# A change to a kernel

A Trainium2 kernel in raw Bass. Each change is traced through the code before it is run; then its result is given, and at the end why.

## The kernel

This version passes the check below.

~~~python
from contextlib import ExitStack
import numpy as np
import concourse.bass as bass
from concourse import mybir
F32 = mybir.dt.float32
F32R = mybir.dt.float32r
I32 = mybir.dt.int32
ALU = mybir.AluOpType
ACT = mybir.ActivationFunctionType
P = 128
FIELDS = 26
VECS = FIELDS + 1
SLOT = 32
PER_MM = P // SLOT
QS = P // PER_MM
TILES_PER_CHUNK = 2
FGROUP = 4
LOOKED_UP = [2, 3, 7, 9, 10, 18]
GROUPS = [[0, 4, 8, 12], [1, 6, 11, 16], [5, 13, 21], [14, 20, 26], [15, 17, 19], [22, 23, 24, 25]]
GATHERED = [f for group in GROUPS for f in group if f < FIELDS]
assert sorted(GATHERED + LOOKED_UP) == list(range(FIELDS))
BANK = 512
PAIRS = FIELDS * VECS // 2
FIRST_PAIR = [f * (f - 1) // 2 for f in range(VECS)]
GRAM_M = P - SLOT + FIELDS
GRAM_Q = 8
def dlrm_tower(nc, x, ids, lookup_ids, tables, w1, b1, w2, b2, w3, y):
    B, D = x.shape
    T = B // P
    CHUNKS = T // TILES_PER_CHUNK
    H1, H2 = w1.shape[1], w2.shape[1]
    M1, M2 = H1 // P, H2 // P
    NCOL = TILES_PER_CHUNK * P
    SQ = TILES_PER_CHUNK * QS
    PAIR_CHUNKS = [(c, min(P, PAIRS - c)) for c in range(0, PAIRS, P)]
    K1 = len(PAIR_CHUNKS) + 1
    ROWS = tables[LOOKED_UP[0]].shape[0]
    KT = -(-ROWS // P)
    KP = ROWS // KT
    assert all(tables[f].shape[0] == ROWS == KT * KP for f in LOOKED_UP)
    NL = len(LOOKED_UP)
    ONEHOTS = NL // 2
    assert NL == 2 * ONEHOTS
    x_v = x.rearrange("(p t) d -> p t d", t=T)
    ids_v = ids.rearrange("(p t) f -> p t f", t=T)
    y_v = y.rearrange("(p t) o -> p (t o)", t=T)
    with ExitStack() as ctx:
        def sb(name, shape, dt=F32):
            return ctx.enter_context(nc.sbuf_tensor(name, shape, dt))
        def ps(name, shape):
            return ctx.enter_context(nc.psum_tensor(name, shape, F32))
        def sem(name):
            return ctx.enter_context(nc.semaphore(name))
        idx = [sb(f"idx{s}", [P, FIELDS], I32) for s in range(2)]
        rows = [sb(f"rows{s}", [P, len(GATHERED) + 1, D]) for s in range(2)]
        place = {f: n for n, f in enumerate(GATHERED + [FIELDS])}
        vecs = sb("vecs", [P, TILES_PER_CHUNK, QS, PER_MM, SLOT])
        staged = [sb(f"staged{b}", [P, KT * D]) for b in range(2)]
        table_hi = sb("table_hi", [KP, NL, KT, D], F32R)
        table_lo = sb("table_lo", [KP, NL, KT, D], F32R)
        row_no_i = sb("row_no_i", [KP, KT], I32)
        row_no = sb("row_no", [KP, KT])
        ids_bc = [sb(f"ids_bc{h}", [KP, ONEHOTS, NCOL], I32) for h in range(2)]
        onehot = sb("onehot", [KP, ONEHOTS, KT, NCOL], F32R)
        gram = sb("gram", [P, FIELDS, TILES_PER_CHUNK, QS])
        inter = sb("inter", [P, TILES_PER_CHUNK, FIRST_PAIR[-1] + SLOT])
        pairs_hi = sb("pairs_hi", [P, len(PAIR_CHUNKS), NCOL], F32R)
        pairs_lo = sb("pairs_lo", [P, len(PAIR_CHUNKS), NCOL], F32R)
        dense_next = sb("dense_next", [P, NCOL])
        dense_hi = sb("dense_hi", [P, NCOL], F32R)
        dense_lo = sb("dense_lo", [P, NCOL], F32R)
        hid1 = [sb(f"hid1_{b}", [P, NCOL]) for b in range(2)]
        hid1_hi = sb("hid1_hi", [P, M1, NCOL], F32R)
        hid1_lo = sb("hid1_lo", [P, M1, NCOL], F32R)
        hid2 = sb("hid2", [P, M2, NCOL])
        w1_hi = sb("w1_hi", [P, K1, H1], F32R)
        w1_lo = sb("w1_lo", [P, K1, H1], F32R)
        w2_hi = sb("w2_hi", [P, M1, H2], F32R)
        w2_lo = sb("w2_lo", [P, M1, H2], F32R)
        w3_sb = sb("w3_sb", [P, M2])
        b1_sb = sb("b1_sb", [P, M1])
        b2_sb = sb("b2_sb", [P, M2])
        y_sb = sb("y_sb", [P, T])
        ident = sb("ident", [P, P])
        tr_ps = [ps(f"tr_ps{b}", [P, FGROUP, P]) for b in range(2)]
        gram_ps = [ps(f"gram_ps{b}", [P, 2, BANK]) for b in range(2)]
        tower_ps = [ps(f"tower_ps{b}", [P, BANK]) for b in range(2)]
        weights_loaded = sem("weights_loaded")
        staged_loaded = [sem(f"staged_loaded{b}") for b in range(2)]
        staged_hi = sem("staged_hi")
        staged_split = sem("staged_split")
        hi_ready = sem("hi_ready")
        hid1_split = sem("hid1_split")
        row_no_done = sem("row_no_done")
        row_no_ready = sem("row_no_ready")
        ids_bc_loaded = [sem(f"ids_bc_loaded{h}") for h in range(2)]
        onehot_ready = [sem(f"onehot_ready{n}") for n in range(ONEHOTS)]
        idx_loaded = [sem(f"idx_loaded{s}") for s in range(2)]
        rows_loaded = [[sem(f"rows_loaded{s}_{g}") for g in range(len(GROUPS))] for s in range(2)]
        dense_loaded = [sem(f"dense_loaded{s}") for s in range(2)]
        ident_zeroed = sem("ident_zeroed")
        ident_ready = sem("ident_ready")
        pads_ready = sem("pads_ready")
        samples_up = [sem(f"samples_up{s}") for s in range(TILES_PER_CHUNK)]
        dense_ready = sem("dense_ready")
        tr_ready = sem("tr_ready")
        tr_evac = [sem(f"tr_evac{b}") for b in range(2)]
        gram_ready = sem("gram_ready")
        gram_evac = [sem(f"gram_evac{b}") for b in range(2)]
        tower_ready = sem("tower_ready")
        tower_evac = [sem(f"tower_evac{b}") for b in range(2)]
        y_stored = sem("y_stored")
        pool_gate = sem("pool_gate")
        pe_gate = sem("pe_gate")
        NG = len(GROUPS)
        TRS = NL + TILES_PER_CHUNK * NG
        DENSE_USE = NL + [FIELDS in group for group in GROUPS].index(True)
        assert NG % 2 == 0
        TR_USES = TRS // 2
        GR = QS // GRAM_Q
        GRS = TILES_PER_CHUNK * GR
        SPLITS = 1 + len(PAIR_CHUNKS)
        C1, C2 = 10, 16
        rows_of = lambda s: [("rows", s, g) for g in range(NG)]
        grams_of = lambda s: [("gram", s, r) for r in range(GR)]
        samples_of = lambda s: [("samples", s, f) for f in range(1, VECS)]
        pairs = [("pairs", c) for c in range(len(PAIR_CHUNKS))]
        layer1s, layer2s = [("layer1", m) for m in range(M1)], [("layer2", m) for m in range(M2)]
        layer3s = [("layer3", s) for s in range(TILES_PER_CHUNK)]
        def between(a, b):
            out, used = [], 0
            for n, step in enumerate(a):
                out.append(step)
                until = len(b) * (n + 1) // len(a)
                out += b[used:until]
                used = until
            return out
        TOWER = samples_of(1) + pairs + layer1s + layer2s + layer3s
        onehots_of = lambda h: [("onehots", h, o, k) for o in range(ONEHOTS) for k in range(KT)]
        lookups = [("lookup", n) for n in range(NL)]
        ROUND = (rows_of(0) + between(grams_of(0), samples_of(1)) + rows_of(1) + pairs
                 + between(between(grams_of(1), layer1s), between(onehots_of(0), samples_of(0)[:C1]))
                 + [("dense",)] + samples_of(0)[C1:C2]
                 + between(between(lookups[:ONEHOTS], layer2s + layer3s), onehots_of(1))
                 + lookups[ONEHOTS:] + samples_of(0)[C2:])
        N_P = len(PAIR_CHUNKS)
        AT_P = 0
        AT_1 = AT_P + N_P
        AT_2 = AT_1 + M1
        AT_3 = AT_2 + M2
        USES = AT_3 + 1
        assert USES % 2 == 0 and TRS % 2 == 0 and GRS % 2 == 0
        def chunks_of_w1(c, n):
            return [(w1_hi[0:n, c, :], w1_lo[0:n, c, :], w1[c * P:c * P + n, :])]
        pair_rows = [chunks_of_w1(c, size)[0] for c, (at, size) in enumerate(PAIR_CHUNKS)]
        dense_rows = (w1_hi[:, K1 - 1, :], w1_lo[:, K1 - 1, :], w1[PAIRS:PAIRS + D, :])
        LOADS = [[(table_hi[:, n].rearrange("p k d -> p (k d)"), table_lo[:, n].rearrange("p k d -> p (k d)"),
                   tables[f].rearrange("(p k) d -> p (k d)", k=KT))] for n, f in enumerate(LOOKED_UP)]
        w1_parts = pair_rows + [dense_rows]
        LOADS += [w1_parts[c:c + 2] for c in range(0, K1, 2)]
        LOADS += [[(w2_hi[:, c, :], w2_lo[:, c, :], w2[c * P:(c + 1) * P, :]) for c in range(M1)]]
        def staged_at(load):
            at = 0
            for hi, lo, src in LOADS[load]:
                rows_, cols = src.shape
                yield staged[load % 2][0:rows_, at:at + cols], hi, lo, src
                at += cols
        def staged_count(load):
            return 16 * sum(len(LOADS[n]) for n in range(load % 2, load + 1, 2))
        def gathered(g, chunks):
            return 16 * len([f for f in GROUPS[g] if f < FIELDS]) * chunks
        def transposed(s, chunks):
            return TRS * (chunks - 1) + NL + (s + 1) * NG
        def lookup_out(n):
            return tr_ps[n % 2][:, 0:TILES_PER_CHUNK, :]
        block = ctx.enter_context(nc.Block())
        @block.sync
        def _(sp):
            def load_ids_bc(h, chunk):
                sp.dma_start(ids_bc[h][:], lookup_ids[h * ONEHOTS:(h + 1) * ONEHOTS, bass.ds(chunk * NCOL, NCOL)]
                             .unsqueeze(0).to_broadcast([KP, ONEHOTS, NCOL])).then_inc(ids_bc_loaded[h], 16)
            def load_next_ids_bc(h, chunk):
                sp.wait_ge(onehot_ready[ONEHOTS - 1], 2 * chunk - 1 + h)
                load_ids_bc(h, chunk)
            def load_tiles(i, first=False):
                for s in range(TILES_PER_CHUNK):
                    t = bass.ds(i * TILES_PER_CHUNK + s, 1)
                    if not first:
                        sp.wait_ge(tr_ready, transposed(s, i))
                    sp.dma_start(idx[s][:], ids_v[:, t, :].rearrange("p a f -> p (a f)")).then_inc(idx_loaded[s], 16)
                    sp.dma_start(rows[s][:, place[FIELDS], :],
                                 x_v[:, t, :].rearrange("p a d -> p (a d)")).then_inc(dense_loaded[s], 16)
            load_tiles(0, first=True)
            load_ids_bc(0, 0)
            for n in range(len(LOADS)):
                if n >= 2:
                    sp.wait_ge(staged_split, n - 1)
                for dst, _, _, src in staged_at(n):
                    sp.dma_start(dst, src).then_inc(staged_loaded[n % 2], 16)
                if n == 1:
                    load_ids_bc(1, 0)
                if n == NL:
                    load_next_ids_bc(0, 1)
            with sp.Fori(1, CHUNKS - 1) as i:
                load_next_ids_bc(1, i)
                load_tiles(i)
                load_next_ids_bc(0, i + 1)
            load_next_ids_bc(1, CHUNKS - 1)
            load_tiles(CHUNKS - 1)
            for b in range(2):
                sp.wait_ge(tower_evac[b], CHUNKS * USES // 2 + 1)
            sp.dma_start(y_v, y_sb[:]).then_inc(y_stored, 16)
            sp.wait_ge(y_stored, 16)
        @block.gpsimd
        def _(pool):
            pool.memset(ident[:], 0.0).then_inc(ident_zeroed, 1)
            pool.wait_ge(ident_zeroed, 1)
            pool.affine_select(out=ident[:], in_=ident[:], compare_op=ALU.not_equal, fill=1.0, base=0,
                               pattern=[[-1, P]], channel_multiplier=1).then_inc(ident_ready, 1)
            pool.iota(row_no_i[:], pattern=[[1, KT]], base=0, channel_multiplier=KT).then_inc(row_no_done, 1)
            for s in range(2):
                pool.memset(vecs[:, s, :, :, VECS:SLOT], 0.0).then_inc(pads_ready, 1)
            pool.wait_ge(pads_ready, TILES_PER_CHUNK)
            pool.memset(gram[P - SLOT:P, :, :, :], 0.0).then_inc(pads_ready, 1)
            def gather_tile(i, s, first=False):
                if not first:
                    pool.wait_ge(tr_ready, transposed(s, i))
                pool.wait_ge(idx_loaded[s], 16 * i + 16)
                pool.sem_inc(pool_gate)
                for g, group in enumerate(GROUPS):
                    for f in group:
                        if f < FIELDS:
                            pool.indirect_dma_start(
                                out=rows[s][:, place[f], :], out_offset=None, in_=tables[f][:, :],
                                in_offset=bass.IndirectOffsetOnAxis(ap=idx[s][:, f:f + 1], axis=0),
                            ).then_inc(rows_loaded[s][g], 16)
            for s in range(TILES_PER_CHUNK):
                gather_tile(0, s, first=True)
            with pool.Fori(1, CHUNKS) as i:
                for s in range(TILES_PER_CHUNK):
                    gather_tile(i, s)
        @block.tensor
        def _(pe):
            pe.wait_ge(ident_ready, 1)
            def look_up(i, n, first=False):
                pe.wait_ge(tr_evac[n % 2], TR_USES * i + n // 2 + 1)
                pe.wait_ge(onehot_ready[n % ONEHOTS], 2 * i + n // ONEHOTS + 1)
                if first:
                    pe.wait_ge(staged_split, n + 1)
                products = [(part, k) for part in (table_hi, table_lo) for k in range(KT)]
                for part, k in products:
                    last = nc.tensor.matmul(lookup_out(n), part[:, n, k, :], onehot[:, n % ONEHOTS, k, :],
                                            start=(part, k) == products[0], stop=(part, k) == products[-1])
                last.then_inc(tr_ready, 1)
            def transpose_rows(i, s, g):
                group = GROUPS[g]
                n = NL + s * NG + g
                pe.wait_ge(rows_loaded[s][g], gathered(g, i + 1))
                if FIELDS in group:
                    pe.wait_ge(dense_loaded[s], 16 * (i + 1))
                pe.wait_ge(tr_evac[n % 2], TR_USES * i + n // 2 + 1)
                for k, f in enumerate(group):
                    last = nc.tensor.transpose(tr_ps[n % 2][:, k, :], rows[s][:, place[f], :], ident[:])
                last.then_inc(tr_ready, 1)
            def gram_products(i, s, r):
                if r == 0:
                    for b in range(2):
                        pe.wait_ge(tr_evac[b], TR_USES * i + (NL + (s + 1) * NG + 1 - b) // 2 + 1)
                n = s * GR + r
                pe.wait_ge(gram_evac[n % 2], 2 * (GRS // 2 * i + n // 2 + 1))
                for k in range(GRAM_Q):
                    q = r * GRAM_Q + k
                    o = gram_ps[n % 2][0:GRAM_M, k // 4, (k % 4) * PER_MM * FIELDS:(k % 4 + 1) * PER_MM * FIELDS]
                    last = nc.tensor.matmul(o, vecs[:, s, q, :, :].rearrange("p j f -> p (j f)")[:, 0:GRAM_M],
                                            vecs[:, s, q, :, 1:VECS], start=True, stop=True)
                last.then_inc(gram_ready, 1)
            def tower_bank(i, n):
                pe.wait_ge(tower_evac[n % 2], USES // 2 * i + n // 2 + 1)
                return tower_ps[n % 2]
            def tower_evacuated(i, n):
                for b in range(2):
                    pe.wait_ge(tower_evac[b], USES // 2 * i + (n + 1 - b) // 2 + 1)
            def pairs_up(i, c):
                if c == 0:
                    for up in samples_up:
                        pe.wait_ge(up, FIELDS * (i + 1) + 1)
                at, size = PAIR_CHUNKS[c]
                o = tower_bank(i, AT_P + c)
                for s in range(TILES_PER_CHUNK):
                    last = nc.tensor.transpose(o[0:size, s * P:(s + 1) * P], inter[:, s, at:at + size], ident[:])
                last.then_inc(tower_ready, 1)
            def products(out, terms):
                for n, (w, x) in enumerate(terms):
                    last = nc.tensor.matmul(out, w, x, start=n == 0, stop=n == len(terms) - 1)
                last.then_inc(tower_ready, 1)
            def layer1(i, m):
                if m == 0:
                    pe.wait_ge(dense_ready, i + 1)
                    tower_evacuated(i, AT_1)
                o = tower_bank(i, AT_1 + m)
                terms = []
                for c, (at, size) in enumerate(PAIR_CHUNKS + [(PAIRS, D)]):
                    w_hi, w_lo = (w[0:size, c, m * P:(m + 1) * P] for w in (w1_hi, w1_lo))
                    x_hi, x_lo = ((pairs_hi[0:size, c, :], pairs_lo[0:size, c, :]) if at < PAIRS
                                  else (dense_hi[:], dense_lo[:]))
                    terms += [(w_hi, x_hi), (w_hi, x_lo), (w_lo, x_hi)]
                products(o[:, 0:NCOL], terms)
            def layer2(i, m):
                if m == 0:
                    pe.wait_ge(hid1_split, M1 * (i + 1) + 2)
                o = tower_bank(i, AT_2 + m)
                terms = []
                for c in range(M1):
                    w_hi, w_lo = (w[:, c, m * P:(m + 1) * P] for w in (w2_hi, w2_lo))
                    terms += [(w_hi, hid1_hi[:, c, :]), (w_hi, hid1_lo[:, c, :]), (w_lo, hid1_hi[:, c, :])]
                products(o[:, 0:NCOL], terms)
            def layer3(i, s):
                if s == 0:
                    tower_evacuated(i, AT_3)
                o = tower_bank(i, AT_3)
                for c in range(M2):
                    last = nc.tensor.matmul(o[:, s:s + 1], hid2[:, c, s * P:(s + 1) * P], w3_sb[:, c:c + 1],
                                            start=c == 0, stop=c == M2 - 1)
                if s == TILES_PER_CHUNK - 1:
                    last.then_inc(tower_ready, 1)
            tower = {"pairs": pairs_up, "layer1": layer1, "layer2": layer2, "layer3": layer3}
            def chunk(i, first=False, last=False):
                for stage, *at in ROUND:
                    if stage == "rows":
                        transpose_rows(i, *at)
                    elif stage == "gram":
                        gram_products(i, *at)
                    elif stage in tower and not first:
                        tower[stage](i - 1, *at)
                    elif stage == "lookup" and not last:
                        look_up(i + 1, *at)
            for n in range(NL):
                look_up(0, n, first=True)
            chunk(0, first=True)
            pe.wait_ge(staged_split, len(LOADS))
            pe.wait_ge(weights_loaded, 16 * 3)
            with pe.Fori(1, CHUNKS - 1) as i:
                chunk(i)
            chunk(CHUNKS - 1, last=True)
            for stage, *at in TOWER:
                if stage in tower:
                    tower[stage](CHUNKS - 1, *at)
        def evacuate(eng, copy, relu, mine, quads, make_onehots=None, subtract=None):
            act_too = subtract is None
            assert act_too == (mine == DENSE_USE % 2)
            def split_load(load):
                parts = list(staged_at(load))
                if act_too:
                    eng.wait_ge(staged_loaded[load % 2], staged_count(load))
                    for whole, hi, lo, _ in parts:
                        last = copy(hi, whole)
                    last.then_inc(staged_hi, 1)
                else:
                    eng.wait_ge(staged_hi, load + 1)
                    for whole, hi, lo, _ in parts:
                        last = subtract(lo, whole, hi)
                    last.then_inc(staged_split, 1)
            def evac_lookup(i, n):
                if act_too:
                    eng.wait_ge(tr_ready, TRS * i + n + 1)
                    out = vecs[:, :, :, :, LOOKED_UP[n]].rearrange("p s q j -> p s j q")
                    src = lookup_out(n).rearrange("p s (j q) -> p s j q", j=PER_MM)
                    copy(out, src).then_inc(tr_evac[n % 2], 1)
            def evac_rows(i, s, g):
                group = GROUPS[g]
                n = NL + s * NG + g
                if n % 2 != mine:
                    return
                step = group[1] - group[0]
                eng.wait_ge(tr_ready, TRS * i + n + 1)
                out = vecs[:, s, :, :, group[0]:group[-1] + 1:step].rearrange("p q j f -> p f j q")
                src = tr_ps[mine][:, 0:len(group), :].rearrange("p f (j q) -> p f j q", j=PER_MM)
                if group[-1] == FIELDS:
                    copy(dense_next[:, s * P:(s + 1) * P], tr_ps[mine][:, len(group) - 1, :])
                copy(out, src).then_inc(tr_evac[mine], 1)
            def evac_gram(i, s, r, first):
                n = s * GR + r
                eng.wait_ge(gram_ready, GRS * i + n + 1)
                if r == 0 and not first:
                    eng.wait_ge(samples_up[s], FIELDS * i + 1)
                for j in quads:
                    quad = slice(j * SLOT, min((j + 1) * SLOT, GRAM_M))
                    src = gram_ps[n % 2][quad, :, 0:4 * PER_MM * FIELDS].rearrange(
                        "p b (k j f) -> p b k j f", k=4, j=PER_MM)[:, :, :, j, :]
                    out = gram[quad, :, s, r * GRAM_Q:(r + 1) * GRAM_Q].rearrange(
                        "p f (b k) -> p b k f", b=2)
                    last = copy(out, src)
                last.then_inc(gram_evac[n % 2], 1)
            def samples(i, s, f):
                if f == 1:
                    for b in range(2):
                        eng.wait_ge(gram_evac[b], 2 * (GRS // 2 * i + (s + 1) * GR // 2 + 1))
                eng.wait_ge(samples_up[s], FIELDS * i + f)
                nc.vector.transpose(inter[:, s, FIRST_PAIR[f]:FIRST_PAIR[f] + SLOT],
                                    gram[:, f - 1, s, :]).then_inc(samples_up[s], 1)
            def keep_dense(i):
                if act_too:
                    eng.wait_ge(tr_evac[mine], TR_USES * i + (NL + TILES_PER_CHUNK * NG + 1 - mine) // 2 + 1)
                    copy(dense_hi[:], dense_next[:]).then_inc(hi_ready, 1)
                else:
                    eng.wait_ge(hi_ready, SPLITS * i + 1)
                    subtract(dense_lo[:], dense_next[:], dense_hi[:]).then_inc(dense_ready, 1)
            def evac_tower(i, stage, at):
                n = {"pairs": AT_P, "layer1": AT_1, "layer2": AT_2, "layer3": AT_3}[stage] + at
                o = tower_ps[n % 2]
                if stage == "pairs":
                    size = PAIR_CHUNKS[at][1]
                    src = o[0:size, 0:NCOL]
                    hi, lo = (part[0:size, at, :] for part in (pairs_hi, pairs_lo))
                    if act_too:
                        eng.wait_ge(tower_ready, USES * i + n + 1)
                        copy(hi, src).then_inc(hi_ready, 1)
                    else:
                        eng.wait_ge(hi_ready, SPLITS * i + at + 2)
                        subtract(lo, src, hi).then_inc(tower_evac[n % 2], 1)
                    return
                if stage == "layer1":
                    bias = b1_sb[:, at:at + 1]
                    if act_too:
                        eng.wait_ge(tower_ready, USES * i + n + 1)
                        relu(hid1_hi[:, at, :], o[:, 0:NCOL], bias)
                        eng.wait_ge(hid1_split, M1 * i + at + 1)
                        relu(hid1[at % 2][:], o[:, 0:NCOL], bias).then_inc(tower_evac[n % 2], 1)
                    else:
                        eng.wait_ge(tower_evac[n % 2], USES // 2 * i + n // 2 + 2)
                        subtract(hid1_lo[:, at, :], hid1[at % 2][:], hid1_hi[:, at, :]).then_inc(hid1_split, 1)
                    return
                if not act_too:
                    return
                if stage == "layer2":
                    eng.wait_ge(tower_ready, USES * i + n + 1)
                    relu(hid2[:, at, :], o[:, 0:NCOL], b2_sb[:, at:at + 1]).then_inc(tower_evac[n % 2], 1)
                elif at == TILES_PER_CHUNK - 1:
                    eng.wait_ge(tower_ready, USES * i + AT_3 + 1)
                    copy(y_sb[:, bass.ds(i * TILES_PER_CHUNK, TILES_PER_CHUNK)],
                         tower_ps[AT_3 % 2][:, 0:TILES_PER_CHUNK]).then_inc(tower_evac[AT_3 % 2], 1)
            def chunk(i, first=False, last=False):
                if first:
                    eng.wait_ge(weights_loaded, 16 * 3)
                    splits = iter(range(NL, len(LOADS)))
                for stage, *at in ROUND:
                    if stage == "rows":
                        evac_rows(i, *at)
                    elif stage == "gram":
                        evac_gram(i, *at, first)
                        if first and (load := next(splits, None)) is not None:
                            split_load(load)
                    elif stage == "samples":
                        s, f = at
                        if not act_too and not (first and s == 1):
                            samples(i - s, s, f)
                    elif stage == "onehots":
                        if not (act_too or last):
                            make_onehots(i + 1, *at)
                    elif stage == "lookup":
                        if not last:
                            evac_lookup(i + 1, *at)
                    elif stage == "dense":
                        keep_dense(i)
                    elif not first:
                        evac_tower(i - 1, stage, *at)
            for evac in (tr_evac[mine], gram_evac[0], gram_evac[1], tower_evac[mine], hid1_split):
                eng.sem_inc(evac)
            if not act_too:
                for up in samples_up:
                    eng.sem_inc(up)
            for load in range(NL):
                split_load(load)
            for step in between(lookups, onehots_of(1)):
                if step in lookups:
                    evac_lookup(0, step[1])
                elif not act_too:
                    make_onehots(0, *step[1:])
            eng.wait_ge(pads_ready, 3)
            chunk(0, first=True)
            with eng.Fori(1, CHUNKS - 1) as i:
                chunk(i)
            chunk(CHUNKS - 1, last=True)
            for stage, *at in TOWER:
                if stage != "samples":
                    evac_tower(CHUNKS - 1, stage, *at)
                elif not act_too:
                    samples(CHUNKS - 1, *at)
        @block.vector
        def _(dve):
            def copy(o, a):
                return nc.vector.tensor_copy(o, a)
            def relu(o, a, bias):
                return nc.vector.tensor_scalar(o, a, bias, 0.0, ALU.add, ALU.max)
            dve.wait_ge(row_no_done, 1)
            nc.vector.tensor_copy(row_no[:], row_no_i[:]).then_inc(row_no_ready, 1)
            dve.wait_ge(row_no_ready, 1)
            def make_onehots(i, h, o, k):
                if h == 1 and k == 0:
                    dve.wait_ge(tr_ready, TRS * i + o + 1)
                if o == 0 and k == 0:
                    dve.wait_ge(ids_bc_loaded[h], 16 * (i + 1))
                made = nc.vector.tensor_scalar(onehot[:, o, k, :], ids_bc[h][:, o, :], row_no[:, k:k + 1], None,
                                               ALU.is_equal)
                if k == KT - 1:
                    made.then_inc(onehot_ready[o], 1)
            for o in range(ONEHOTS):
                for k in range(KT):
                    make_onehots(0, 0, o, k)
            def subtract(o, a, b):
                return nc.vector.tensor_tensor(o, a, b.bitcast(F32), ALU.subtract)
            evacuate(dve, copy, relu, 0, [0], make_onehots, subtract)
        @block.scalar
        def _(act):
            with nc.allow_non_contiguous_dma(reason="biases and W_top3 one value per partition"):
                act.dma_start(w3_sb[:], w3.rearrange("(c p) o -> p (c o)", p=P)).then_inc(weights_loaded, 16)
                act.dma_start(b1_sb[:], b1.rearrange("(c p) -> p c", p=P)).then_inc(weights_loaded, 16)
                act.dma_start(b2_sb[:], b2.rearrange("(c p) -> p c", p=P)).then_inc(weights_loaded, 16)
            def copy(o, a):
                return nc.scalar.activation(o, a, ACT.Copy)
            def relu(o, a, bias):
                return nc.scalar.activation(o, a, ACT.Relu, bias=bias)
            evacuate(act, copy, relu, 1, [1, 2, 3])
def kernel(**inputs):
    import numpy as _np
    import concourse.bacc as _bacc
    from concourse import mybir as _mybir
    from concourse.bass_utils import run_bass_kernel_spmd as _run
    nc = _bacc.Bacc("TRN2", target_bir_lowering=False, num_devices=1)
    arrays, aps = {}, {}
    for name, a in inputs.items():
        a = _np.ascontiguousarray(a)
        arrays[f"in_{name}"] = a
        aps[name] = nc.dram_tensor(f"in_{name}", a.shape, _mybir.dt.from_np(a.dtype), kind="ExternalInput").ap()
    order = _np.ascontiguousarray(inputs["ids"]).reshape(P, -1, FIELDS)[:, :, LOOKED_UP].transpose(2, 1, 0)
    arrays["in_lookup_ids"] = _np.ascontiguousarray(order).reshape(len(LOOKED_UP), -1)
    lookup_ids = nc.dram_tensor("in_lookup_ids", arrays["in_lookup_ids"].shape, _mybir.dt.int32, kind="ExternalInput").ap()
    first_row = [a * FIELDS - a * (a - 1) // 2 for a in range(VECS)]
    rows = [first_row[a] + f - a - 1 for f in range(VECS) for a in range(f)]
    rows += range(PAIRS, PAIRS + P)
    arrays["in_W_top1"] = _np.ascontiguousarray(inputs["W_top1"])[rows]
    y = nc.dram_tensor("out_y", (inputs["ids"].shape[0], 1), _mybir.dt.float32, kind="ExternalOutput").ap()
    dlrm_tower(nc, aps["r_dense_x"], aps["ids"], lookup_ids, [aps[f"tbl_{f}"] for f in range(FIELDS)],
               aps["W_top1"], aps["b_top1"], aps["W_top2"], aps["b_top2"], aps["W_top3"], y)
    return _run(nc, [arrays], core_ids=[0]).results[0]["out_y"]
~~~

## The check

Each version is built for the chip and then run in the instruction-level simulator with its race detector on. The run must end, and the outputs must be finite and agree with the reference within bounds. A version can fail by a data race, a semaphore race, a deadlock, NaN or inf, wrong values, a read of memory that it has not written, or a refusal by the build. The simulator fills memory that was never written with NaN and refuses most reads of bytes that still belong to an earlier tile. The race detector takes semaphore waits and drains, with what follows from them, as order. Queue order serves between TensorE's matmuls and transposes, except in the row-tile case below; on another engine it does not order a compute instruction's write after an earlier compute instruction's read, whatever the distance. It also counts as data races, when nothing orders them, two engines on one PSUM bank and 32-partition quadrant, reads included; two matmuls from different row tiles of one tiling mode into one bank and quadrant; and two Pool instructions in which different Q7 cores both read or both write the same 16 partitions, the cores being counted from each operand's start partition. A wait on an engine's compute instruction covers its earlier compute instructions. Most reads of SBUF or PSUM bytes last written under another tensor's name are refused, padding included.

## Change 1, to the kernel above

~~~diff
--- before.py
+++ after.py
@@ -1,4 +1,5 @@
 from contextlib import ExitStack
+from itertools import product
 import numpy as np
 import concourse.bass as bass
 from concourse import mybir
@@ -104,7 +105,7 @@
         samples_up = [sem(f"samples_up{s}") for s in range(TILES_PER_CHUNK)]
         dense_ready = sem("dense_ready")
         tr_ready = sem("tr_ready")
-        tr_evac = [sem(f"tr_evac{b}") for b in range(2)]
+        tr_evac = sem("tr_evac")
         gram_ready = sem("gram_ready")
         gram_evac = [sem(f"gram_evac{b}") for b in range(2)]
         tower_ready = sem("tower_ready")
@@ -114,19 +115,9 @@
         pe_gate = sem("pe_gate")
         NG = len(GROUPS)
         TRS = NL + TILES_PER_CHUNK * NG
-        DENSE_USE = NL + [FIELDS in group for group in GROUPS].index(True)
-        assert NG % 2 == 0
-        TR_USES = TRS // 2
         GR = QS // GRAM_Q
         GRS = TILES_PER_CHUNK * GR
         SPLITS = 1 + len(PAIR_CHUNKS)
-        C1, C2 = 10, 16
-        rows_of = lambda s: [("rows", s, g) for g in range(NG)]
-        grams_of = lambda s: [("gram", s, r) for r in range(GR)]
-        samples_of = lambda s: [("samples", s, f) for f in range(1, VECS)]
-        pairs = [("pairs", c) for c in range(len(PAIR_CHUNKS))]
-        layer1s, layer2s = [("layer1", m) for m in range(M1)], [("layer2", m) for m in range(M2)]
-        layer3s = [("layer3", s) for s in range(TILES_PER_CHUNK)]
         def between(a, b):
             out, used = [], 0
             for n, step in enumerate(a):
@@ -135,15 +126,29 @@
                 out += b[used:until]
                 used = until
             return out
-        TOWER = samples_of(1) + pairs + layer1s + layer2s + layer3s
-        onehots_of = lambda h: [("onehots", h, o, k) for o in range(ONEHOTS) for k in range(KT)]
-        lookups = [("lookup", n) for n in range(NL)]
-        ROUND = (rows_of(0) + between(grams_of(0), samples_of(1)) + rows_of(1) + pairs
-                 + between(between(grams_of(1), layer1s), between(onehots_of(0), samples_of(0)[:C1]))
-                 + [("dense",)] + samples_of(0)[C1:C2]
-                 + between(between(lookups[:ONEHOTS], layer2s + layer3s), onehots_of(1))
-                 + lookups[ONEHOTS:] + samples_of(0)[C2:])
         N_P = len(PAIR_CHUNKS)
+        S1, S2, H0, H1 = 8, 16, 16, 24
+        def of(chunk, stage, *counts):
+            return [(chunk, stage, *at) for at in product(*counts)]
+        rows_of = lambda s: of(0, "rows", [s], range(NG))
+        grams_of = lambda s: of(0, "gram", [s], range(GR))
+        samples_of = lambda s: of(0, "samples", [s], range(1, VECS))
+        onehots_of = lambda h: of(1, "onehots", [h], range(ONEHOTS), range(KT))
+        before = lambda steps: [(chunk - 1, *step) for chunk, *step in steps]
+        lookups = of(1, "lookup", range(NL))
+        pairs, layer1s = of(-1, "pairs", range(N_P)), of(-1, "layer1", range(M1))
+        layer2s, layer3s = of(-1, "layer2", range(M2)), of(-1, "layer3", range(TILES_PER_CHUNK))
+        ROUND = (between(between(before(lookups[ONEHOTS:]), rows_of(0)),
+                         between(before(onehots_of(1)[H1:]), before(samples_of(1)[S2:])))
+                 + pairs
+                 + between(between(grams_of(0), layer1s), onehots_of(0)[:H0])
+                 + between(between(rows_of(1), layer2s), onehots_of(0)[H0:])
+                 + between(between(grams_of(1), layer3s), samples_of(0))
+                 + of(0, "dense") + samples_of(1)[:S1]
+                 + between(lookups[:ONEHOTS], between(onehots_of(1)[:H1], samples_of(1)[S1:S2])))
+        TR_USE = {tuple(at): n for n, at in enumerate(
+            [at for ahead in (1, 0) for chunk, *at in ROUND if chunk == ahead and at[0] in ("lookup", "rows")])}
+        assert len(TR_USE) == TRS and all(TR_USE["lookup", n] < TR_USE["rows", 0, NG - 1] for n in range(NL))
         AT_P = 0
         AT_1 = AT_P + N_P
         AT_2 = AT_1 + M1
@@ -170,9 +175,9 @@
         def gathered(g, chunks):
             return 16 * len([f for f in GROUPS[g] if f < FIELDS]) * chunks
         def transposed(s, chunks):
-            return TRS * (chunks - 1) + NL + (s + 1) * NG
+            return TRS * (chunks - 1) + TR_USE["rows", s, NG - 1] + 1
         def lookup_out(n):
-            return tr_ps[n % 2][:, 0:TILES_PER_CHUNK, :]
+            return tr_ps[TR_USE["lookup", n] % 2][:, 0:TILES_PER_CHUNK, :]
         block = ctx.enter_context(nc.Block())
         @block.sync
         def _(sp):
@@ -243,7 +248,7 @@
         def _(pe):
             pe.wait_ge(ident_ready, 1)
             def look_up(i, n, first=False):
-                pe.wait_ge(tr_evac[n % 2], TR_USES * i + n // 2 + 1)
+                pe.wait_ge(tr_evac, TRS * i + TR_USE["lookup", n] + 1)
                 pe.wait_ge(onehot_ready[n % ONEHOTS], 2 * i + n // ONEHOTS + 1)
                 if first:
                     pe.wait_ge(staged_split, n + 1)
@@ -254,18 +259,17 @@
                 last.then_inc(tr_ready, 1)
             def transpose_rows(i, s, g):
                 group = GROUPS[g]
-                n = NL + s * NG + g
+                n = TR_USE["rows", s, g]
                 pe.wait_ge(rows_loaded[s][g], gathered(g, i + 1))
                 if FIELDS in group:
                     pe.wait_ge(dense_loaded[s], 16 * (i + 1))
-                pe.wait_ge(tr_evac[n % 2], TR_USES * i + n // 2 + 1)
+                pe.wait_ge(tr_evac, TRS * i + n + 1)
                 for k, f in enumerate(group):
                     last = nc.tensor.transpose(tr_ps[n % 2][:, k, :], rows[s][:, place[f], :], ident[:])
                 last.then_inc(tr_ready, 1)
             def gram_products(i, s, r):
                 if r == 0:
-                    for b in range(2):
-                        pe.wait_ge(tr_evac[b], TR_USES * i + (NL + (s + 1) * NG + 1 - b) // 2 + 1)
+                    pe.wait_ge(tr_evac, transposed(s, i + 1) + 2)
                 n = s * GR + r
                 pe.wait_ge(gram_evac[n % 2], 2 * (GRS // 2 * i + n // 2 + 1))
                 for k in range(GRAM_Q):
@@ -323,31 +327,25 @@
                                             start=c == 0, stop=c == M2 - 1)
                 if s == TILES_PER_CHUNK - 1:
                     last.then_inc(tower_ready, 1)
-            tower = {"pairs": pairs_up, "layer1": layer1, "layer2": layer2, "layer3": layer3}
-            def chunk(i, first=False, last=False):
-                for stage, *at in ROUND:
-                    if stage == "rows":
-                        transpose_rows(i, *at)
-                    elif stage == "gram":
-                        gram_products(i, *at)
-                    elif stage in tower and not first:
-                        tower[stage](i - 1, *at)
-                    elif stage == "lookup" and not last:
-                        look_up(i + 1, *at)
-            for n in range(NL):
-                look_up(0, n, first=True)
-            chunk(0, first=True)
+            stages = {"rows": transpose_rows, "gram": gram_products, "pairs": pairs_up,
+                      "layer1": layer1, "layer2": layer2, "layer3": layer3}
+            def take_round(i, chunks, first=False):
+                for chunk, stage, *at in ROUND:
+                    if chunk in chunks:
+                        if stage == "lookup":
+                            look_up(i + chunk, *at, first)
+                        elif stage in stages:
+                            stages[stage](i + chunk, *at)
+            take_round(-1, [1], first=True)
+            take_round(0, [0, 1], first=True)
             pe.wait_ge(staged_split, len(LOADS))
             pe.wait_ge(weights_loaded, 16 * 3)
             with pe.Fori(1, CHUNKS - 1) as i:
-                chunk(i)
-            chunk(CHUNKS - 1, last=True)
-            for stage, *at in TOWER:
-                if stage in tower:
-                    tower[stage](CHUNKS - 1, *at)
-        def evacuate(eng, copy, relu, mine, quads, make_onehots=None, subtract=None):
+                take_round(i, [-1, 0, 1])
+            take_round(CHUNKS - 1, [-1, 0])
+            take_round(CHUNKS, [-1])
+        def evacuate(eng, copy, quads, relu=None, make_onehots=None, subtract=None):
             act_too = subtract is None
-            assert act_too == (mine == DENSE_USE % 2)
             def split_load(load):
                 parts = list(staged_at(load))
                 if act_too:
@@ -362,22 +360,22 @@
                     last.then_inc(staged_split, 1)
             def evac_lookup(i, n):
                 if act_too:
-                    eng.wait_ge(tr_ready, TRS * i + n + 1)
+                    eng.wait_ge(tr_ready, TRS * i + TR_USE["lookup", n] + 1)
                     out = vecs[:, :, :, :, LOOKED_UP[n]].rearrange("p s q j -> p s j q")
                     src = lookup_out(n).rearrange("p s (j q) -> p s j q", j=PER_MM)
-                    copy(out, src).then_inc(tr_evac[n % 2], 1)
+                    copy(out, src).then_inc(tr_evac, 1)
             def evac_rows(i, s, g):
+                if not act_too:
+                    return
                 group = GROUPS[g]
-                n = NL + s * NG + g
-                if n % 2 != mine:
-                    return
+                n = TR_USE["rows", s, g]
                 step = group[1] - group[0]
                 eng.wait_ge(tr_ready, TRS * i + n + 1)
                 out = vecs[:, s, :, :, group[0]:group[-1] + 1:step].rearrange("p q j f -> p f j q")
-                src = tr_ps[mine][:, 0:len(group), :].rearrange("p f (j q) -> p f j q", j=PER_MM)
+                src = tr_ps[n % 2][:, 0:len(group), :].rearrange("p f (j q) -> p f j q", j=PER_MM)
                 if group[-1] == FIELDS:
-                    copy(dense_next[:, s * P:(s + 1) * P], tr_ps[mine][:, len(group) - 1, :])
-                copy(out, src).then_inc(tr_evac[mine], 1)
+                    copy(dense_next[:, s * P:(s + 1) * P], tr_ps[n % 2][:, len(group) - 1, :])
+                copy(out, src).then_inc(tr_evac, 1)
             def evac_gram(i, s, r, first):
                 n = s * GR + r
                 eng.wait_ge(gram_ready, GRS * i + n + 1)
@@ -400,7 +398,7 @@
                                     gram[:, f - 1, s, :]).then_inc(samples_up[s], 1)
             def keep_dense(i):
                 if act_too:
-                    eng.wait_ge(tr_evac[mine], TR_USES * i + (NL + TILES_PER_CHUNK * NG + 1 - mine) // 2 + 1)
+                    eng.wait_ge(tr_evac, TRS * (i + 1) + 2)
                     copy(dense_hi[:], dense_next[:]).then_inc(hi_ready, 1)
                 else:
                     eng.wait_ge(hi_ready, SPLITS * i + 1)
@@ -439,77 +437,67 @@
                     eng.wait_ge(tower_ready, USES * i + AT_3 + 1)
                     copy(y_sb[:, bass.ds(i * TILES_PER_CHUNK, TILES_PER_CHUNK)],
                          tower_ps[AT_3 % 2][:, 0:TILES_PER_CHUNK]).then_inc(tower_evac[AT_3 % 2], 1)
-            def chunk(i, first=False, last=False):
-                if first:
-                    eng.wait_ge(weights_loaded, 16 * 3)
-                    splits = iter(range(NL, len(LOADS)))
-                for stage, *at in ROUND:
+            def take_round(i, chunks, fill=False, first=False):
+                weights = iter(range(NL, len(LOADS)) if first else [])
+                for chunk, stage, *at in ROUND:
+                    if chunk not in chunks:
+                        continue
                     if stage == "rows":
                         evac_rows(i, *at)
                     elif stage == "gram":
                         evac_gram(i, *at, first)
-                        if first and (load := next(splits, None)) is not None:
+                        if (load := next(weights, None)) is not None:
                             split_load(load)
-                    elif stage == "samples":
-                        s, f = at
-                        if not act_too and not (first and s == 1):
-                            samples(i - s, s, f)
-                    elif stage == "onehots":
-                        if not (act_too or last):
-                            make_onehots(i + 1, *at)
-                    elif stage == "lookup":
-                        if not last:
-                            evac_lookup(i + 1, *at)
                     elif stage == "dense":
                         keep_dense(i)
-                    elif not first:
-                        evac_tower(i - 1, stage, *at)
-            for evac in (tr_evac[mine], gram_evac[0], gram_evac[1], tower_evac[mine], hid1_split):
-                eng.sem_inc(evac)
-            if not act_too:
-                for up in samples_up:
-                    eng.sem_inc(up)
-            for load in range(NL):
-                split_load(load)
-            for step in between(lookups, onehots_of(1)):
-                if step in lookups:
-                    evac_lookup(0, step[1])
-                elif not act_too:
-                    make_onehots(0, *step[1:])
+                    elif stage == "lookup":
+                        if fill and at[0] == 0:
+                            for load in range(NL):
+                                split_load(load)
+                        evac_lookup(i + chunk, *at)
+                    elif stage not in ("samples", "onehots"):
+                        evac_tower(i + chunk, stage, *at)
+                    elif not act_too:
+                        {"samples": samples, "onehots": make_onehots}[stage](i + chunk, *at)
+            if act_too:
+                for _ in range(2):
+                    eng.sem_inc(tr_evac)
+                for b in range(2):
+                    eng.sem_inc(tower_evac[b])
+            else:
+                for s in range(TILES_PER_CHUNK):
+                    eng.sem_inc(samples_up[s])
+                eng.sem_inc(hid1_split)
+                eng.sem_inc(hid1_split)
+            for b in range(2):
+                eng.sem_inc(gram_evac[b])
+            take_round(-1, [1], fill=True)
             eng.wait_ge(pads_ready, 3)
-            chunk(0, first=True)
+            eng.wait_ge(weights_loaded, 16 * 3)
+            take_round(0, [0, 1], first=True)
             with eng.Fori(1, CHUNKS - 1) as i:
-                chunk(i)
-            chunk(CHUNKS - 1, last=True)
-            for stage, *at in TOWER:
-                if stage != "samples":
-                    evac_tower(CHUNKS - 1, stage, *at)
-                elif not act_too:
-                    samples(CHUNKS - 1, *at)
+                take_round(i, [-1, 0, 1])
+            take_round(CHUNKS - 1, [-1, 0])
+            take_round(CHUNKS, [-1])
         @block.vector
         def _(dve):
             def copy(o, a):
                 return nc.vector.tensor_copy(o, a)
-            def relu(o, a, bias):
-                return nc.vector.tensor_scalar(o, a, bias, 0.0, ALU.add, ALU.max)
             dve.wait_ge(row_no_done, 1)
             nc.vector.tensor_copy(row_no[:], row_no_i[:]).then_inc(row_no_ready, 1)
             dve.wait_ge(row_no_ready, 1)
             def make_onehots(i, h, o, k):
                 if h == 1 and k == 0:
-                    dve.wait_ge(tr_ready, TRS * i + o + 1)
+                    dve.wait_ge(tr_ready, TRS * i + TR_USE["lookup", o] + 1)
                 if o == 0 and k == 0:
                     dve.wait_ge(ids_bc_loaded[h], 16 * (i + 1))
                 made = nc.vector.tensor_scalar(onehot[:, o, k, :], ids_bc[h][:, o, :], row_no[:, k:k + 1], None,
                                                ALU.is_equal)
                 if k == KT - 1:
                     made.then_inc(onehot_ready[o], 1)
-            for o in range(ONEHOTS):
-                for k in range(KT):
-                    make_onehots(0, 0, o, k)
             def subtract(o, a, b):
                 return nc.vector.tensor_tensor(o, a, b.bitcast(F32), ALU.subtract)
-            evacuate(dve, copy, relu, 0, [0], make_onehots, subtract)
+            evacuate(dve, copy, [0], make_onehots=make_onehots, subtract=subtract)
         @block.scalar
         def _(act):
             with nc.allow_non_contiguous_dma(reason="biases and W_top3 one value per partition"):
@@ -520,7 +508,7 @@
                 return nc.scalar.activation(o, a, ACT.Copy)
             def relu(o, a, bias):
                 return nc.scalar.activation(o, a, ACT.Relu, bias=bias)
-            evacuate(act, copy, relu, 1, [1, 2, 3])
+            evacuate(act, copy, [1, 2, 3], relu=relu)
 def kernel(**inputs):
     import numpy as _np
     import concourse.bacc as _bacc
~~~

### Trace

1. The hunks in order.
- `product` is imported.
- `tr_evac` becomes one semaphore for both `tr_ps` banks.
- `DENSE_USE`, `TR_USES`, `C1`, `C2` and the old step lists go. `between` stays.
- `S1, S2, H0, H1 = 8, 16, 16, 24` and a new `ROUND` with chunk offsets -1, 0, 1 arrive; `TR_USE` numbers the `tr_ps` uses.
- `transposed` and `lookup_out` follow `TR_USE`.
- PE's `look_up`, `transpose_rows` and `gram_products` wait on the single `tr_evac`; `take_round` replaces `chunk`.
- `evacuate` loses `mine`. ScalarE alone evacuates lookups and rows, and the initial increments move.
- `keep_dense` waits on `TRS * (i + 1) + 2`. The vector block drops `relu` and its leading one-hot loop.

2. Shadowing. Does `H1 = 24` damage the layer width `H1`? `M1`, `w1_hi` and `w1_lo` are built before the assignment, and later code slices by `m * P`. No later line reads the width, so this closes.

3. `TR_USE` and `tr_evac`. TRS = 6 + 2*6 = 18. The chunk-1 items come first: lookups 0, 1, 2 are uses 0, 1, 2. The chunk-0 items follow: lookup 3, rows 0 and 1, lookup 4, rows 2 and 3, lookup 5, rows 4 and 5 (uses 3 to 11), then the second tile's rows (12 to 17). Both PE and ScalarE walk this order. ScalarE adds 2 at the start, so `TRS * i + n + 1` for use 5 of chunk 0 is 6, which means four evacuations, uses 0 to 3. Bank 5 % 2 last held use 3, so it is free. For s = 0, `transposed(0, 1) + 2` is 14: twelve evacuations, every lookup included. For s = 1 it is 20. `keep_dense` needs 20 at chunk 0, which ScalarE's own eighteen evacuations reach. Only ScalarE increments, so no two increments compete.

4. Moved initial increments. `hid1_split` gets 2 from VectorE, both `tower_evac` get 1 from ScalarE, each `gram_evac` gets 2 (one per engine), and each `samples_up` gets 1. The wait values are unchanged, so the totals agree.

5. One-hot reuse. Can chunk i+1's h = 0 one-hots overwrite `onehot` while lookups 3 to 5 of chunk i read it? They follow the first `("gram", 0, 0)` in `ROUND`, and VectorE waits there on `gram_ready`, which PE raises after those lookups. The Trainium skill's TensorE page says matmuls start and complete in program order. Half 1 waits on `tr_ready` for its own lookup. Closed.

6. `dense_next`. Does ScalarE's next row copy overwrite it while VectorE's `subtract(dense_lo, ...)` still reads? The copy waits on `tr_ready` past lookup 3. Lookup 3 waits on a half-1 one-hot that VectorE issues after the subtract, and a wait covers that engine's earlier instructions. Ordered.

7. PSUM sharing. Lookup and row banks have one reader now. `gram_ps` is still split by quadrant, 0 for VectorE and 1 to 3 for ScalarE; the Trainium skill's PSUM page says different quadrants of one bank do not collide.

8. Prologue. VectorE makes half 0, then at lookup 0 splits six loads, then makes half 1; ScalarE's split stands at the same place. PE's `look_up` waits on `staged_split`. SP's reload waits on `onehot_ready[2] >= 1`, met by half 0. Three weight loads are split after the first grams of round 0. No cycle appears here.

9. The first piece of `ROUND`: `between(before(onehots_of(1)[H1:]), before(samples_of(1)[S2:]))`. What does `between(a, b)` return if `a` is empty? `for n, step in enumerate(a):` never runs and `return out` gives []. The only statement that adds from `b`, `out += b[used:until]`, is inside that loop. All of `b` is lost, here samples f = 17 to 26 of the second tile (ten steps).

10. Is `a` empty? `onehots_of(1)` has ONEHOTS * KT = 3 * KT entries, so `[24:]` is empty for KT ≤ 8. ROWS comes from the inputs and is not printed. Evidence: `staged` holds KT * D columns (D = 128) and receives two W_top1 parts at once, or all M1 parts of W_top2. KT = 8 gives 1024 columns, just 2 * 512 or 4 * 256; a table of 1000 or 1024 rows gives KT = 8 and passes the `ROWS == KT * KP` assertion.

11. Space as a second bound. Of the buffers scaling with KT, the tables take 6144 per unit, `onehot` 3072 and `staged` 1024, together 10240 bytes. The rest, with widths 512 and 256, is about 117000 bytes. KT = 8 makes about 199000 and KT = 9 about 209000, while KT = 10 makes about 219000, above the roughly 208 KiB (212992 bytes) of the SBUF page. KT = 9 needs a row count between 1025 and 1152 divisible by 9, an unusual table; KT = 10 needs narrower layers. The value 24 also equals 3 * 8, the whole list. KT = 8 is by far the likeliest.

12. The consequence with KT = 8. The remaining s = 1 samples are `[:8]` and `[8:16]`, f = 1 to 16. `samples_up[1]` begins at 1 and reaches 17 in round 0. In round 1, `pairs_up(0, 0)` waits `pe.wait_ge(up, FIELDS * (i + 1) + 1)`, that is 27. The next increments to this semaphore are VectorE's samples of chunk 1, placed after `evac_gram(1, 0, 0)`, whose `gram_ready` comes from PE after that wait; PE never reaches it. ScalarE waits on `tower_ready` 1 for the first pairs evacuation, and SP waits on `tr_ready`. Every schedule stops there. Later rounds and the tail use the same list, so nothing restores the samples.

13. Were KT above 8, `a` would be non-empty, `until` would end at `len(b)`, and all ten samples would run; `inter` would then be complete for `pairs_up`, and steps 3 to 8 leave nothing else open.

14. Weighing. The lost samples stop PE at its first `pairs_up` on every schedule, before any output is stored. No race or build refusal was found ahead of it. The uncertainty is KT alone, which the printed lines do not fix. The forecast is a hang.

Verdict before the run: it deadlocks (chance of passing: 14 in 100).

### Result

The version deadlocked.

~~~text
DeadlockException: Deadlock detected!
simulate(): machine quiescent with 7 timeline(s) still parked — deadlock:
  Core 0: ACT waits for PE, PE waits for DVE, DVE waits for ACT.
  The program has branches, so an instruction said to be still to come may never run.
  Core 0: ACT is stuck at I-2454 (Activation, kernel.py:508): tower_ready (Sem141) is 0 and must be >= 1. PE I-894 (Matmult, kernel.py:294) would add 1, but comes 2 instructions after I-2771, where PE is stuck; 29 more instructions would add to it.
  Core 0: PE is stuck at I-2771 (FusedRegOps, just before kernel.py:294): samples_up1 (Sem134) is 17 and must be >= 27. DVE I-2082 (StreamTranspose, kernel.py:397) would add 1, but comes 112 instructions after I-1867, where DVE is stuck; 31 more instructions would add to it.
  Core 0: DVE is stuck at I-1867 (TensorTensor, kernel.py:499): hi_ready (Sem105) is 1 and must be >= 2. ACT I-2454 (Activation, kernel.py:508) would add 1, but ACT is stuck at it; 10 more instructions would add to it.
  Core 0: PL is stuck at I-372 (EventSemaphore, just before kernel.py:238): tr_ready (Sem136) is 30 and must be >= 36. PE I-783 (Matmult, kernel.py:257) adds 1 on each pass of its loop, and PE is stuck in that loop at I-2771; 32 more instructions would add to it.
  Core 0: SP is stuck at I-2761 (FusedRegOps, just before kernel.py:195): tr_ready (Sem136) is 30 and must be >= 36. PE I-783 (Matmult, kernel.py:257) adds 1 on each pass of its loop, and PE is stuck in that loop at I-2771; 32 more instructions would add to it.
~~~

## Trying a fix

Steps 9, 10 and 12 found it: the message's PE wait, `samples_up1` 17 against 27, lacks the ten samples dropped by `between` when `onehots_of(1)[H1:]` is empty. A repair must return the remainder of `b`; mending `between` covers every call and any KT.

~~~diff
--- before.py
+++ after.py
@@ -126,5 +126,5 @@
                 out += b[used:until]
                 used = until
-            return out
+            return out + b[used:]
         N_P = len(PAIR_CHUNKS)
         S1, S2, H0, H1 = 8, 16, 16, 24
~~~

With `a` empty, `used` stays 0 and samples 17 to 26 return, so `samples_up[1]` reaches 27 before `pairs_up(0, 0)`. Otherwise `used` ends at `len(b)` and nothing changes. The restored samples wait only on VectorE's own increments, precede the next `evac_gram` and add no buffer. Tower rounds and the tail now run for the first time, so a hidden race there is the remaining risk; none shows in the recounted waits. Chance of passing: 90 in 100.

The patched version passed the check.

The run confirms that returning the remainder of `b` ends the deadlock and that the restored rounds pass in the simulator; the patched version was not run on a chip. The patch cures the fault: it adds no wait and gives up no part of the change. With a non-empty `a`, `used` ends at `len(b)`, so the other calls of `between` drop nothing and need no mending; the call around the mended one now also places the ten samples.

## Why change 1 failed

An increment that is never issued cannot meet a wait, on any schedule; the rule comes from the code. Before the change `between` had the same loop, but each list passed as `a` (grams, lookups, the first half's one-hots, and interleavings that begin with these) had entries, so all of `b` came out. A chip would hang too, by that arithmetic (not run on a chip).

The trace in hindsight. The forecast of a hang was right, by the real cause. Steps 9, 10 and 12 decided it, and the passing run bears them out. The printed 17 settles that `a` was empty, so KT is at most 8; exactly 8 stays unproved. Steps 10 and 11 rested on row counts and layer widths that are not printed. Step 12 rightly put VectorE's next samples after `evac_gram(1, 0, 0)`; the run shows VectorE parked earlier, at `hi_ready` 2, a wait that the step did not list. The patched version's pass supports steps 3 to 8 in the simulator only.

To carry over. When a change feeds sliced lists to an interleaving helper, run the helper with an empty first list and count that every step of the second comes out, then compare that count with the semaphore value waited for.
